# A change to a kernel

A Trainium2 kernel in raw Bass. Each change is traced through the code before it is run; then its result is given, and at the end why.

## The inputs

The reference program's inputs, by name, type and shape:

~~~text
x: float32 [32, 64, 128]
ctx_1024: float32 [32, 64, 128]
L0_xattn_Wq: float32 [128, 128]
L0_xattn_bq: float32 [128]
L0_xattn_Wk: float32 [128, 128]
L0_xattn_bk: float32 [128]
L0_xattn_Wv: float32 [128, 128]
L0_xattn_bv: float32 [128]
L0_xattn_Wo: float32 [128, 128]
L0_xattn_bo: float32 [128]
L0_ffn_w_gate: float32 [128, 8]
L0_ffn_w_g: float32 [8, 128, 176]
L0_ffn_w_u: float32 [8, 128, 176]
L0_ffn_w_d: float32 [8, 176, 128]
L1_xattn_Wq: float32 [128, 128]
L1_xattn_bq: float32 [128]
L1_xattn_Wk: float32 [128, 128]
L1_xattn_bk: float32 [128]
L1_xattn_Wv: float32 [128, 128]
L1_xattn_bv: float32 [128]
L1_xattn_Wo: float32 [128, 128]
L1_xattn_bo: float32 [128]
L1_ffn_gate_w: float32 [128, 8]
L1_ffn_W1: float32 [8, 128, 512]
L1_ffn_b1: float32 [8, 512]
L1_ffn_W2: float32 [8, 512, 128]
L1_ffn_b2: float32 [8, 128]
~~~

## The kernel

This version passes the check below. Parts that the changes do not touch are left out, as marked.

~~~python
import itertools
from contextlib import ExitStack
import numpy as np
import concourse.bass as bass
from concourse import mybir
F32 = mybir.dt.float32
F16 = mybir.dt.float16
BF16 = mybir.dt.bfloat16
U32 = mybir.dt.uint32
ALU = mybir.AluOpType
ACT = mybir.ActivationFunctionType
AX = mybir.AxisListType
P = 128
SEQ = 64
PER_TILE = P // SEQ
D = 128
HEADS = 16
HD = D // HEADS
PAIRS = HEADS // 2
QUADS = 4
QUAD = HEADS // QUADS
HALF = HEADS * SEQ // 2
VW = HD + 1
EXPERTS = 8
# ... lines 25 to 29 left out
G = 4
EPS = 1e-5
WSCALE = 1024.0
ASCALE = 16.0
ROW = D + 4
SLOTS = 2048
ST = 256
# ... lines 37 to 43 stand in the diff
    if not isinstance(value, int) or value > 0:
        eng.wait_ge(sem, value)
def build(nc, a, out):
    tokens = a["x"].shape[0] * a["x"].shape[1]
    TILES = tokens // P
    GROUPS = TILES // G
    GT = G * P
    with ExitStack() as ctx:
        def sb(name, shape, dt):
            return ctx.enter_context(nc.sbuf_tensor(name, shape, dt))
        def sems(names, suffix=""):
            return {n: ctx.enter_context(nc.semaphore(n + suffix)) for n in names.split()}
# ... lines 56 to 67 left out
        iota8 = sb("iota8", [P, EXPERTS], F32)
# ... lines 69 to 84 left out
        gate_raw = sb("gate_raw", [P, 2, EXPERTS], F32)
        gate_w = sb("gate_w", [P, 2, 2, EXPERTS], F16)
        b2_rows = sb("b2_rows", [P, EXPERTS, D], F16)
        before16 = sb("before16", [P, P], F16)
        every16 = sb("every16", [P, P], F16)
        table = sb("table", [P, TABLE], F32)
        token_id = table[:, 0:16]
        multiples = table[:, 16:24]
        lane = table[:, 24:25]
# ... lines 94 to 97 left out
        first_row = table[:, 160:168]
# ... lines 99 to 108 left out
        rows32 = w0_words[:, 0:TILES * ROW].rearrange("p (t r) -> p t r", r=ROW)
        slots32 = w0_words[:, TILES * ROW:(TILES + 2 * LOADS) * ROW].rearrange("p (m h r) -> p m h r", m=LOADS, r=ROW)
# ... lines 111 to 118 left out
        sums = keys[:, :, :, :].rearrange("p i j k -> p (i j k)").bitcast(F32)[:, 0:2 * TILES * D].rearrange("p (c t d) -> p c t d", c=2, d=D)
# ... lines 120 to 125 left out
        def carve(shape, dt):
            n = int(np.prod(shape)) * (4 if dt == F32 else 2) // 4
            ap = area[:, used[0]:used[0] + n]
            used[0] += n
            assert used[0] <= 12400, used
            if dt != F32:
                ap = ap.bitcast(dt)
            names = "abcd"[:len(shape)]
            if len(shape) > 1:
                ap = ap.rearrange(f"p ({' '.join(names)}) -> p {' '.join(names)}", **dict(zip(names[1:], shape[1:])))
            return ap
        probs = carve([2, HEADS * SEQ], F32)
        pT = carve([2, 2, PAIRS, P], F16)
        p_f = carve([2, 4 * P], F32)
# ... lines 140 to 146 stand in the diff
        xT32 = carve([2, GT], F32)
        assert used[0] <= 8192 - 1024
        used[0] = 0
        ctx_raw = carve([TILES, D], F32)
        used[0] = 0
        act_f = carve([4, GT], F32)
        gated = carve([4, GT], F32)
        hid = carve([4, 2, GT], F16)
        combT = carve([tokens], F16)
        fx = carve([2, G * P], F32)
# ... lines 157 to 159 left out
        logits = carve([TILES, EXPERTS], F32)
        top_v = carve([TILES, 8], F32)
        top_i = carve([TILES, 8], F32).bitcast(U32)
        top_f = carve([TILES, 2], F32)
        diff = carve([TILES], F32)
        prob = carve([TILES, 2], F32)
        one_hot = carve([2, TILES, EXPERTS], F32)
        comb = carve([TILES, EXPERTS], F32)
        comb_words = used[0]
        comb16 = carve([TILES, P], F16)
        comb_end = used[0]
# ... lines 171 to 178 stand in the diff
        spans = carve([EXPERTS, 8], F32)
        tile_e, tile_n, tile_row = (carve([MT], F32) for n in range(3))
        expert_i, row_i = (carve([MT], F32).bitcast(U32) for n in range(2))
        own_e = carve([MT], F32)
        to_row = carve([MT, 2], F32).bitcast(U32)
        own, to_now = (carve([2, 2], F32) for n in range(2))
        assert used[0] <= comb_end
        used[0] = comb_end
        xT_now = fx[:, 0, 0:2 * P].rearrange("p (n k) -> p n k", n=2)
# ... lines 188 to 190 left out
        ps = ctx.enter_context(nc.psum_tensor("ps", [P, 8, 512], F32))
        half_bank = [ps[:, b, :].bitcast(F16) for b in range(8)]
        m_bank = ps[:, 7, 2 * P:2 * P + P // 2].bitcast(BF16)
        PARTS = ((0, 4), (4, 8), (8, 12), (12, 15), (15, 16))
        part_bank = (0, 1, 2, 3, 5)
        POOL_ROWS = 12
# ... lines 197 to 206 stand in the diff
        sorted_rows = nc.dram_tensor("sorted_rows", (EXPERTS * SLOTS + ST, ROW), U32).ap()
        expert_sums = nc.dram_tensor("expert_sums", (2 * SLOTS + MT * ST, D), F32).ap()
        w_in = [a["L0_ffn_w_g"].rearrange("e d m -> d e m"), a["L0_ffn_w_u"].rearrange("e d m -> d e m"),
                a["L0_ffn_w_d"].rearrange("e m d -> (e m) d").rearrange("(j p) d -> p j d", p=P)]
# ... lines 211 to 216 left out
        x_dram = a["x"].rearrange("b s d -> (b s) d").rearrange("(t p) d -> p t d", p=P)
        c_dram = a["ctx_1024"].rearrange("b s d -> (b s) d").rearrange("(t p) d -> p t d", p=P)
        out_dram = out.rearrange("b s d -> (b s) d").rearrange("(t p) d -> p t d", p=P)
# ... lines 220 to 229 stand in the diff
            hi, lo = (vals[rows, c, 2 * j:2 * j + 2, :, :, h2, 0:HD].rearrange("p t b a v -> p (t b) a v") for c in range(2))
            return hi, lo, f
        block = ctx.enter_context(nc.Block())
        @block.sync
        def _(sp):
            sp.dma_start(ident[:, :], a["ident"]).then_inc(s["ids"], 16)
            def load_weights(l):
                for n in range(4 * l, 4 * l + 4):
                    sp.dma_start(w_raw[:, n, :], a[W_NAMES[n]]).then_inc((s["ld_w0"], s["ld_w1"])[l], 16)
# ... lines 239 to 244 left out
            def place_keys(l, part):
# ... lines 246 to 250 left out
                for n in range(QUADS):
                    for j in range(QUAD):
                        rows = slice(32 * n + HD * j, 32 * n + HD * j + HD)
# ... lines 254 to 282 left out
            sp.wait_ge(A["s_ps"], TILES)
            for r in (0, 32):
                sp.dma_start(b2_raw[r:r + 1, :, :], a["L1_ffn_b2"].rearrange("(o e) d -> o e d", o=1)).then_inc(s["b2"], 16)
            for c in range(2, len(chunks)):
                sp.wait_ge(s["ch_lo"], PIECES + 2 * (c - 1))
                load_chunk(c)
            place_keys(1, 0)
            place_keys(1, 1)
            sp.wait_ge(s["ch_lo"], PIECES + 2 * len(chunks))
# ... lines 292 to 313 stand in the diff
            for n, name in enumerate(["L0_xattn_bq", "L0_xattn_bk", "L0_xattn_bv", "L1_xattn_bq", "L1_xattn_bk", "L1_xattn_bv"]):
                act.dma_start(col_raw[N_B1 + n:N_B1 + n + 1, :], a[name].rearrange("(o p) -> o p", o=1)).then_inc(s["ld_k"], 16)
            def weights_high(l):
                act.wait_ge(s["wt_ps"], l + 1)
                nc.scalar.activation(wq32[:, l, :], ps[:, 6, 0:P], ACT.Copy, scale=ASCALE).then_inc(s["wt_hi"], 1)
                nc.scalar.activation(wT[:, 0, 4 * l + 1:4 * l + 4, :], ps[:, 6, P:4 * P].rearrange("p (a b) -> p a b", a=3),
                                     ACT.Copy, scale=ASCALE).then_inc(s["wt_hi"], 1)
# ... lines 321 to 344 left out
            def attention(l):
                q = A
                def step(t):
# ... lines 348 to 367 left out
                    if alive(t + 2):
                        for h in range(2):
                            act.wait_ge(q["fold"], 2 * T + 5 + h)
                            positive_wait(act, q["p_ps"], 2 * T + 1 + h)
                            nc.scalar.activation(probs[:, t % 2, h * HALF:(h + 1) * HALF], ps[:, 2 * (t % 2) + h, :], ACT.Exp,
                                                 scale=float(HD) ** -0.5 / ASCALE ** 2).then_inc(q["ex"], 1)
# ... lines 374 to 387 left out
            def rows_normalise(j):
                act.wait_ge(F[1]["nm"], j + 1)
                nc.scalar.activation(rows32[:, j, 0:D], x[:, j, :], ACT.Identity, bias=shift[:, j:j + 1], scale=rstd[:, j:j + 1]).then_inc(F[1]["xh"], 1)
            def turned_rows(j):
                q = F[1]
                act.wait_ge(q["xt_ps"], j + 1)
                positive_wait(act, q["lg_ps"], j - 1)
                nc.scalar.activation(xT_now[:, j % 2, :], ps[:, 6, 3 * P:4 * P], ACT.Copy).then_inc(q["xt_hi"], 1)
            def routing_high(q, p):
                t0, t1 = PARTS[p]
                act.wait_ge(q["xt_ps"], p + 1)
# ... lines 399 to 405 stand in the diff
                        turned_rows(t - 3)
                act.wait_ge(q["pr"], 1)
                nc.scalar.activation(prob[:, :, 1], diff, ACT.Exp).then_inc(q["ex"], 1)
                nc.scalar.activation(act_warm[:, 1:2], minus_half[:, :], ACT.Gelu)
            def routing(l):
# ... lines 411 to 413 left out
                act.wait_ge(q["pr"], 1)
# ... lines 415 to 418 left out
            def experts0():
                q = F[0]
                with act.Fori(0, GROUPS // 2) as i:
                    for k in range(2 * STEPS0 + 1):
                        n = 2 * STEPS0 * i + k
                        if k < 2 * STEPS0:
# ... lines 425 to 427 left out
                            nc.scalar.activation(act_f[:, k % 4, :], ps[:, k % 2, :], ACT.Silu,
                                                 scale=1 / WSCALE).then_inc(q["act"], 1)
# ... lines 430 to 440 left out
            def experts1():
# ... lines 442 to 446 left out
                def weigh(j):
                    act.wait_ge(q["down"], j + 1)
                    positive_wait(act, SO[j % 4], 32 * (j // 4))
                    nc.scalar.activation(ys[:, j % 4, :, :], ps[:, 6 + j % 2, 0:ST].rearrange("p (h d) -> p h d", h=2), ACT.Copy,
                                         scale=1 / WSCALE).then_inc(q["y"], 1)
# ... lines 452 to 456 left out
                for j in range(MT):
                    for u in range(2):
# ... lines 459 to 461 left out
                        for f in range(2):
                            nc.scalar.activation(act_f[:, n % 4, f * ST:(f + 1) * ST], ps[:, n % 4, f * ST:(f + 1) * ST], ACT.Gelu,
                                                 bias=b1_now[:, 2 * u + f, j:j + 1], scale=1 / WSCALE).then_inc(q["act"], 1)
# ... lines 465 to 468 left out
                weigh(MT - 2)
                weigh(MT - 1)
                for n in range(4):
# ... lines 472 to 478 stand in the diff
            nc.scalar.activation(bias16[:, :], ps[:, 5, N_B1:N_B1 + 6], ACT.Copy, scale=ASCALE).then_inc(s["cols"], 1)
            act.wait_ge(s["cols"], 1)
            act.wait_ge(s["zero"], 3)
            def context_high(g):
                act.wait_ge(s["ct_ps"], g + 1)
                nc.scalar.activation(ctx_T[:, 0, g * GT:(g + 1) * GT], ps[:, g % 2, :], ACT.Copy).then_inc(s["ct_hi"], 1)
# ... lines 485 to 512 left out
        def _(pool):
# ... lines 514 to 533 left out
            def attention(l):
                q = A
                def step(t):
# ... lines 537 to 548 left out
                    if alive(t + 3):
                        v = (t + 3) % 2
                        pool.wait_ge(q["mx"], 2 * T + 8)
                        positive_wait(pool, q["mt_ps"], T + 2)
                        m4 = mx[:, v, :].rearrange("p (n j) -> p n j", n=QUADS)
                        m_hi, m_lo = (m_cols[:, v, :].rearrange("p (n c j) -> p n c j", n=QUADS, j=QUAD)[:, :, c, :] for c in range(2))
                        nc.gpsimd.tensor_copy(m_hi, m4).then_inc(q["mh"], 1)
                        pool.wait_ge(q["mh"], T + 4)
                        nc.gpsimd.tensor_tensor(m_lo, m4, m_hi, ALU.subtract).then_inc(q["ml"], 1)
                    if alive(t + 1):
                        pool.wait_ge(q["p_f"], T + 2)
                        pool.wait_ge(q["p_hi"], 2 * T + 4)
# ... lines 561 to 568 stand in the diff
            def scatter(t):
# ... lines 570 to 576 stand in the diff
                                                 in_=rows32[:, t, :].bitcast(U32), in_offset=None).then_inc(q["sc"], 16)
            def output_bias_rows():
                pool.wait_ge(s["b2"], 32)
                nc.gpsimd.tensor_scalar(b2_rows[0:1, :, :], b2_raw[0:1, :, :], WSCALE, None, ALU.mult)
                nc.gpsimd.tensor_scalar(b2_hi[32:33, :, :], b2_raw[32:33, :, :], WSCALE, None, ALU.mult).then_inc(s["b2"], 1)
                pool.wait_ge(s["b2"], 33)
                nc.gpsimd.tensor_scalar(b2_raw[32:33, :, :], b2_raw[32:33, :, :], WSCALE, None, ALU.mult).then_inc(s["b2"], 1)
                pool.wait_ge(s["b2"], 34)
                nc.gpsimd.tensor_tensor(b2_rows[32:33, :, :], b2_raw[32:33, :, :], b2_hi[32:33, :, :], ALU.subtract).then_inc(s["b2"], 1)
# ... lines 586 to 595 left out
            with pool.Fori(0, GROUPS // 2) as i:
                for k in range(2 * STEPS0):
                    n = 2 * STEPS0 * i + k
                    pool.wait_ge(q["hi"], n + 1)
                    nc.gpsimd.tensor_tensor(hid[:, k % 4, 1, :], gated[:, k % 4, :], hid[:, k % 4, 0, :],
                                            ALU.subtract).then_inc(q["lo"], 1)
# ... lines 602 to 604 left out
            pool.wait_ge(s["rs"], 3 * TILES)
            for g in range(GROUPS):
                queries_normalise(1, g)
            pool.wait_ge(s["init"], 16 * (5 + FILLS + 1))
# ... lines 609 to 616 stand in the diff
                for h in range(2):
                    nc.gpsimd.indirect_dma_start(out=expert_sums, out_offset=bass.IndirectOffsetOnAxis(ap=to_row[:, j, h:h + 1], axis=0),
                                                 in_=ys[:, j % 4, h, :], in_offset=None).then_inc(SO[j % 4], 16)
        @block.vector
        def _(dve):
# ... lines 622 to 695 left out
            def attention(l):
# ... lines 697 to 699 left out
                def statistics(t):
                    dve.wait_ge(q["res"], TILES * l + t + 1)
                    positive_wait(dve, s["agg"], t + ((2 * l + 1) * TILES - 1))
                    spread(t, t % 2)
                    dve.wait_ge(s["st"], t + (2 * l + 1) * TILES + 1)
                    positive_wait(dve, s["ag"], t + ((2 * l + 1) * TILES - 1))
                    if l == 1:
                        positive_wait(dve, F[1]["nm"], t - 1)
                    mean_var(t % 2)
                    if l == 1:
                        dve.wait_ge(s["agg"], t + 3 * TILES + 1)
                        nc.vector.tensor_scalar(mv[:, t, 1:2], mv_now[:, t % 2, 1:2], EPS, None, ALU.add).then_inc(s["ag"], 1)
                def row_shift(t):
                    dve.wait_ge(s["rs"], t + 3 * TILES + 1)
                    nc.vector.scalar_tensor_tensor(shift[:, t:t + 1], mv_now[:, t % 2, 0:1], -1.0, rstd[:, t:t + 1],
                                                   ALU.mult, ALU.mult).then_inc(F[1]["nm"], 1)
                def step(t):
# ... lines 717 to 719 left out
                        output_bias()
                    if l == 0 and t == 1:
                        small_operands()
# ... lines 723 to 737 stand in the diff
                        rank(F[l], 1)
                    if alive(t + 1):
                        dve.wait_ge(q["p_hi"], 2 * T + 3)
                        positive_wait(dve, q["o_ps"], T)
                        nc.vector.tensor_tensor(pT[:, (t + 1) % 2, 1, 0:4, :].rearrange("p a b -> p (a b)"), ps[:, 4, :],
                                                pT[:, (t + 1) % 2, 0, 0:4, :].rearrange("p a b -> p (a b)"), ALU.subtract).then_inc(q["p_lo"], 1)
                    if alive(t - 2):
                        statistics(t - 2)
# ... lines 746 to 753 left out
                        nc.vector.tensor_tensor(oT[:, u, 1, :], ps[:, 7, 0:P], oT[:, u, 0, :], ALU.subtract).then_inc(q["ot_lo"], 1)
# ... lines 755 to 760 left out
                    if alive(t + 3):
                        v = (t + 3) % 2
                        dve.wait_ge(q["s_ps"], T + 4)
                        positive_wait(dve, q["ml"], T + 2)
                        for h in range(2):
                            nc.vector.tensor_reduce(mx[:, v, h * hh:(h + 1) * hh], ps[:, 2 * v + h, :].rearrange("p (h k) -> p h k", k=SEQ),
                                                    axis=AX.X, op=ALU.max).then_inc(q["mx"], 1)
                    if alive(t - 1):
                        dve.wait_ge(q["y_ps"], T)
# ... lines 770 to 831 stand in the diff
                nc.vector.tensor_tensor(diff, top_v[:, :, 1], top_v[:, :, 0], ALU.subtract).then_inc(q["pr"], 1)
                dve.wait_ge(q["ex"], 1)
                nc.vector.tensor_scalar(diff, prob[:, :, 1], 1.0, None, ALU.add).then_inc(q["pr"], 1)
                dve.wait_ge(q["pr"], 2)
                nc.vector.reciprocal(prob[:, :, 0], diff).then_inc(q["pr"], 1)
                dve.wait_ge(q["pr"], 3)
                nc.vector.tensor_tensor(prob[:, :, 1], prob[:, :, 1], prob[:, :, 0], ALU.mult).then_inc(q["pr"], 1)
# ... lines 839 to 846 stand in the diff
                dve.wait_ge(q["rk"], next(rank_steps))
                nc.vector.tensor_reduce(tiles_of, spans, axis=AX.X, op=ALU.add).then_inc(q["rk"], 1)
                dve.wait_ge(q["rk"], next(rank_steps))
                nc.vector.tensor_tensor(spans, upto, tiles_of.unsqueeze(1).broadcast_to([P, EXPERTS, EXPERTS]), ALU.mult).then_inc(q["rk"], 1)
                dve.wait_ge(q["rk"], next(rank_steps))
                nc.vector.tensor_reduce(ends, spans, axis=AX.X, op=ALU.add).then_inc(q["rk"], 1)
                dve.wait_ge(q["rk"], next(rank_steps))
                nc.vector.tensor_tensor(passed, over_t(tile_id), over_e(ends), ALU.is_ge).then_inc(q["rk"], 1)
                dve.wait_ge(q["rk"], next(rank_steps))
                nc.vector.tensor_reduce(tile_e, passed, axis=AX.X, op=ALU.add).then_inc(q["rk"], 1)
                dve.wait_ge(q["rk"], next(rank_steps))
                nc.vector.tensor_scalar(expert_i, tile_e, EXPERTS - 1.0, None, ALU.min).then_inc(q["tbl"], 1)
                nc.vector.tensor_tensor(weighed, passed, over_e(tiles_of), ALU.mult).then_inc(q["rk"], 1)
                dve.wait_ge(q["rk"], next(rank_steps))
                nc.vector.tensor_reduce(tile_n, weighed, axis=AX.X, op=ALU.add).then_inc(q["rk"], 1)
                dve.wait_ge(q["rk"], next(rank_steps))
                nc.vector.scalar_tensor_tensor(tile_n, tile_n, -float(ST), tile_first, ALU.mult, ALU.add).then_inc(q["rk"], 1)
                dve.wait_ge(q["rk"], next(rank_steps))
                nc.vector.scalar_tensor_tensor(tile_row, tile_e, float(SLOTS), tile_n, ALU.mult, ALU.add).then_inc(q["rk"], 1)
# ... lines 866 to 882 left out
                nc.vector.tensor_tensor(diff, top_v[:, :, 1], top_v[:, :, 0], ALU.subtract).then_inc(q["pr"], 1)
                dve.wait_ge(q["idx"], TILES)
                nc.vector.tensor_copy(top_f, top_i[:, :, 0:2]).then_inc(q["idx"], 1)
# ... lines 886 to 891 left out
                nc.vector.tensor_scalar(diff, prob[:, :, 1], 1.0, None, ALU.add).then_inc(q["pr"], 1)
# ... lines 893 to 895 left out
                nc.vector.tensor_tensor(prob[:, :, 1], prob[:, :, 1], prob[:, :, 0], ALU.mult).then_inc(q["pr"], 1)
# ... lines 897 to 972 left out
            def experts1():
# ... lines 974 to 979 left out
                    nc.vector.tensor_scalar(own[:, j % 2, :], slots32[:, m, :, D], tile_e[:, j:j + 1], -float(SLOTS), ALU.is_equal, ALU.mult).then_inc(q["rk"], 1)
                    dve.wait_ge(q["rk"], next(rank_steps))
                    nc.vector.tensor_tensor(to_now[:, j % 2, :], own[:, j % 2, :], slots32[:, m, :, D + 2], ALU.add).then_inc(q["rk"], 1)
# ... lines 983 to 987 left out
                for j in range(MT):
                    for u in range(2):
# ... lines 990 to 994 left out
                        nc.vector.tensor_tensor(hid1[:, n % 8, 1, :], act_f[:, n % 4, :], hid1[:, n % 8, 0, :], ALU.subtract).then_inc(q["lo"], 1)
                    if j + 2 < MT:
                        arrive(j + 2)
# ... lines 998 to 1008 stand in the diff
                nc.vector.tensor_tensor(ctx_T[:, 1, r], ps[:, g % 2, :], ctx_T[:, 0, r], ALU.subtract).then_inc(s["ct_lo"], 1)
            context_low(0)
            context_low(1)
# ... lines 1012 to 1043 left out
        def _(pe):
# ... lines 1045 to 1049 left out
            def transpose_weights(l):
                pe.wait_ge((s["ld_w0"], s["ld_w1"])[l], 16 * 4)
                for n in range(4):
                    mm = pe.transpose(ps[:, 6, n * P:(n + 1) * P], w_raw[:, 4 * l + n, :], ident[:, :])
# ... lines 1054 to 1099 left out
            def attention(l):
# ... lines 1101 to 1104 left out
                def step(t):
# ... lines 1106 to 1165 left out
                    if alive(t):
# ... lines 1167 to 1174 left out
                        for n in range(PAIRS):
                            w = PER_TILE * 2 * VW
                            mm = three(ps[:, 6, n * w:(n + 1) * w].rearrange("p (b v) -> p b v", b=PER_TILE), (pT[:, t % 2, 0, n, :], pT[:, t % 2, 1, n, :]),
                                       [vals[:, i, t, :, n, :, :].rearrange("p b h v -> p b (h v)") for i in range(2)])
                        mm.then_inc(q["o_ps"], 1)
                def scores(t, v, odd):
                    for first, i in ((0, 0), (0, 1), (2, 0), (0, 2), (2, 1), (2, 2)):
                        n = first + odd
                        rows = slice(32 * n, 32 * n + 32)
                        qi, ki = ((0, 0), (0, 1), (1, 0))[i]
                        for b in range(PER_TILE):
                            tok = slice(P * t + SEQ * b, P * t + SEQ * b + SEQ)
                            mm = pe.matmul(ps[64 * b:64 * b + 64, 2 * v + n // 2, HALF // 2 * odd:HALF // 2 * (odd + 1)].rearrange("p (j k) -> p j k", j=QUAD),
                                           q_T[rows, qi, tok], keys[rows, ki, :, tok], start=(odd == 0 and i == 0), stop=False, skip_group_check=True)
                    return mm
# ... lines 1190 to 1199 stand in the diff
                positive_wait(pe, q["xt_hi"], j)
                pe.transpose(ps[:, 6, 3 * P:4 * P], rows32[:, j, 0:D], ident[:, :]).then_inc(q["xt_ps"], 1)
            def sort_step(t):
                q = F[1]
# ... lines 1204 to 1227 stand in the diff
                if p < 2:
                    pe.wait_ge(A["ex"], 2 * TILES * l + 2 * (TILES - 1))
                elif p < 4:
                    pe.wait_ge(A["ex"], 2 * TILES * (l + 1))
                else:
                    pe.wait_ge(A["p_f"], TILES * (l + 1))
                for t in range(t0, t1):
# ... lines 1235 to 1238 left out
                    mm = pe.transpose(ps[:, part_bank[p], (t - t0) * P:(t - t0 + 1) * P], rows_now[t // G][:, t % G * P:(t % G + 1) * P], ident[:, :])
                mm.then_inc(q["xt_ps"], 1)
            def part_logits(l, p):
                q = F[l]
                t0, t1 = PARTS[p]
                pe.wait_ge(s["small_lo"], 1)
                pe.wait_ge(q["xt_lo"], p + 1)
                for t in range(t0, t1):
                    r = slice(t * P, (t + 1) * P)
                    mm = three(ps[:, part_bank[p], (t - t0) * EXPERTS:(t - t0 + 1) * EXPERTS], (xTa[:, 0, r], xTa[:, 1, r]),
                               (gate_w[:, l, 0, :], gate_w[:, l, 1, :]))
                mm.then_inc(q["lg_ps"], 1)
            def routing(l):
# ... lines 1252 to 1261 left out
                for t in range(TILES):
                    c = (t % 8) * P
                    mm = pe.transpose(half_bank[6 + t // 8][:, c:c + P], comb16[:, t, :], ident16[:, :])
                    if t % 8 == 7:
                        mm.then_inc(q["ct_ps"], 1)
            def down(dst, h, w, first, last):
                for t in range(G):
                    r = slice(t * P, (t + 1) * P)
                    mm = three(dst[:, r], (h[:, 0, r], h[:, 1, r]), w, start=first and t == 0, stop=last, skip_group_check=True)
# ... lines 1271 to 1273 left out
            def place0(n):
                i, k = divmod(n, K0)
                f = slice((k % STEPS0) * P, (k % STEPS0 + 1) * P)
                tok = slice(1024 * i + GT * (k // STEPS0), 1024 * i + GT * (k // STEPS0) + GT)
                return i, k, f, tok
            def gate_up(n):
                i, k, f, tok = place0(n)
# ... lines 1281 to 1308 left out
            def experts1():
# ... lines 1310 to 1347 left out
                for f in range(STEPS1):
                    mm = pe.matmul(ps[:, 3, f * MT:(f + 1) * MT], b1_rows[:, f * P:(f + 1) * P], own_e[0:EXPERTS, :], start=True, stop=True)
# ... lines 1350 to 1392 left out
def constants():
    rows = np.zeros((P, HID0), np.float16)
    for r in (HI_ROW, LO_ROW):
        rows[r + np.arange(HID0) // M0, np.arange(HID0)] = 1
    two = np.zeros((P, P), np.float16)
# ... lines 1398 to 1404 stand in the diff
    table[:, 48:48 + 2 * MT] = 2 * SLOTS + P * np.arange(2 * MT) + lane
    table[:, 96:160] = (np.arange(8)[None, :] <= np.arange(8)[:, None]).reshape(-1)
    table[:, 160:168] = SLOTS * np.arange(8)
    table[:, 168:168 + MT] = ST * np.arange(MT)
    fill = np.zeros((P, 4, ROW), np.float32)
    fill[:, :, D:D + 2] = 255
    fill[:, :, D + 2] = 2 ** 20
    earlier = (lane < np.arange(P)[None, :]).astype(np.float16)
    p, c = np.arange(P)[:, None], np.arange(HALF)[None, :]
# ... lines 1414 to 1429 left out
~~~

## The check

Each version is built for the chip and then run in the instruction-level simulator with its race detector on. The run must end, and the outputs must be finite and agree with the reference within bounds. A version can fail by a data race, a semaphore race, a deadlock, NaN or inf, wrong values, a read of memory that it has not written, or a refusal by the build. The simulator fills memory that was never written with NaN and refuses most reads of bytes that still belong to an earlier tile.

## Change 1, to the kernel above

~~~diff
--- before.py
+++ after.py
@@ -37,7 +37,7 @@
 MT = 23
 LOADS = 4
 FILLS = 16
-SORT_STEPS = 6
+SORT_PARTS = ((0, 4), (4, 8), (8, 10), (10, 12), (12, 14), (14, 15), (15, 16))
 TABLE = 192
 HI_ROW, LO_ROW, HI2_ROW = 0, 32, 64
 def positive_wait(eng, sem, value):
@@ -140,7 +140,6 @@
         mx = carve([2, HEADS], F32)
         m_cols = carve([2, P], BF16)
         m_T = carve([2, P], BF16)
-        rden = carve([2, HEADS], F32)
         o_n = carve([2, P], F32)
         oT = carve([2, 2, P], F16)
         ones_raw = p_f[:, 0, 0:HALF // 2].bitcast(F16)
@@ -171,8 +170,8 @@
         used[0] = comb_words
         pick = carve([TILES, 2, EXPERTS], F32)
         chosen16 = carve([TILES, EXPERTS], F16)
-        ranked = carve([2, EXPERTS], F32)
-        picked = carve([2, 2, EXPERTS], F32)
+        ranked = carve([4, EXPERTS], F32)
+        picked = carve([4, 2, EXPERTS], F32)
         place = carve([TILES, 2], F32).bitcast(U32)
         bases = carve([2, EXPERTS], F32)
         counts, tiles_of, ends = (carve([EXPERTS], F32) for n in range(3))
@@ -197,10 +196,10 @@
         s = sems("ld_x0 ld_x1 ld_x2 ld_x3 ld_c0 ld_c1 ld_c2 ld_c3 ld_w0 ld_w1 ld_k ld_s col_ps cols ids ones wt_ps wt_hi wt_lo ct_ps ct_hi ct_lo "
                  "small_hi small_lo zero st agg ag rs out_d ch0_in ch_in0 ch_in1 ch_hi ch_lo init bv bo_ps bo b2")
         KV = sems("k_ps k_hi k_lo v_ps v_hi v_lo kd0 kd1 xh xt_ps xt q_ps q_hi q_lo", "_kv")
-        A = sems("s_half s_ps mx mh ml mt_ps mt fold ex p_ps p_hi p_f p_lo p_lop o_ps rd on ot_ps ot_hi ot_lo y_ps res", "_a")
+        A = sems("s_half s_ps mx mh ml mt_ps mt fold ex p_ps p_hi p_f p_lo p_lop o_ps on ot_ps ot_hi ot_lo y_ps res", "_a")
         F = [sems("xh xt_ps xt_hi lg_ps lg top idx ex pr up act hi lo down "
                   + ("xd xt_lo oh cb c16 ct_ps ct_a ct_d res t1 gt", "a16 rk_ps rk bs place tbl b1_ps b1 slots_ps xs_hi xs_lo gate y "
-                     "tok nm sc ld0 ld1 ld2 ld3 so0 so1 so2 so3 sum0 sum1 sum2 sum3 add")[l], f"_f{l}") for l in range(2)]
+                     "tok nm wq sc ld0 ld1 ld2 ld3 so0 so1 so2 so3 sum0 sum1 sum2 sum3 add")[l], f"_f{l}") for l in range(2)]
         LD = [F[1][f"ld{n}"] for n in range(LOADS)]
         SO = [F[1][f"so{n}"] for n in range(4)]
         SUM = [F[1][f"sum{n}"] for n in range(GROUPS)]
@@ -220,10 +219,10 @@
         W_NAMES = [f"L{l}_xattn_W{n}" for l in range(2) for n in "qkvo"]
         def alive(t):
             return not isinstance(t, int) or 0 <= t < TILES
-        def pair_chosen(t):
-            return (t - 4) // 2 if t % 2 == 0 and 0 <= t - 4 < TILES else None
-        def pair_ranked(t):
-            return (t - 5) // 2 if t % 2 == 1 and 0 <= t - 5 < TILES else None
+        def part_chosen(t):
+            return next((p for p, (t0, t1) in enumerate(SORT_PARTS) if t == t1 + 2), None)
+        def part_ranked(t):
+            return part_chosen(t - 1)
         def value_parts(j, h2):
             rows = slice(64 * h2, 64 * h2 + 64)
             f = ps[rows, 4 + j % 2, :].rearrange("p (s a h v) -> p s a h v", s=4, h=2, v=HD)[:, :, :, h2, :]
@@ -292,22 +291,26 @@
             sp.dma_start(b1_rows, a["L1_ffn_b1"]).then_inc(s["b2"], 16)
             q = F[1]
             sp.wait_ge(q["tbl"], 2)
+            rows = [sp.value_load(row_i[0:1, j:j + 1], min_val=0, max_val=EXPERTS * SLOTS) for j in range(LOADS)]
             sp.wait_ge(q["sc"], 2 * 16 * TILES)
             for j in range(MT):
                 if j >= LOADS:
                     sp.wait_ge(q["slots_ps"], j - LOADS + 1)
                     sp.wait_ge(q["gate"], j - LOADS + 1)
-                row = sp.value_load(row_i[0:1, j:j + 1], min_val=0, max_val=EXPERTS * SLOTS)
-                sp.dma_start(slots32[:, j % LOADS, :, :].bitcast(U32), sorted_rows[bass.ds(row, ST), :].rearrange("(h p) w -> p h w", p=P)).then_inc(LD[j % LOADS], 16)
+                    rows.append(sp.value_load(row_i[0:1, j:j + 1], min_val=0, max_val=EXPERTS * SLOTS))
+                row = rows[j]
+                sp.dma_start(slots32[:, j % LOADS, :, :].bitcast(U32), sorted_rows[bass.ds(row, ST), :].rearrange("(p h) w -> p h w", h=2)).then_inc(LD[j % LOADS], 16)
             for n in range(4):
                 sp.wait_ge(SO[n], 32 * len(range(n, MT, 4)))
             for g in range(GROUPS):
                 sp.dma_start(sums[:, 0, G * g:G * (g + 1), :],
-                             expert_sums[GT * g:GT * (g + 1), :].rearrange("(t p) d -> p t d", p=P)).then_inc(SUM[g], 16)
+                             expert_sums[0:SLOTS, :].rearrange("(p t) d -> p t d", p=P)[:, G * g:G * (g + 1), :]).then_inc(SUM[g], 16)
             for g in range(GROUPS):
-                sp.wait_ge(q["add"], 2 * G * (g + 1))
-                sp.dma_start(out_dram[:, G * g:G * (g + 1), :], x[:, G * g:G * (g + 1), :]).then_inc(s["out_d"], 16)
-            sp.wait_ge(s["out_d"], 16 * GROUPS)
+                for h in range(2):
+                    t0 = G * g + 2 * h
+                    sp.wait_ge(q["add"], (G + 2) * g + G + h + 1)
+                    sp.dma_start(out_dram[:, t0:t0 + 2, :], x[:, t0:t0 + 2, :]).then_inc(s["out_d"], 16)
+            sp.wait_ge(s["out_d"], 16 * 2 * GROUPS)
         @block.scalar
         def _(act):
             act.wait_ge(s["ones"], 1)
@@ -399,7 +402,7 @@
                 nc.scalar.activation(xTa[:, 0, t0 * P:t1 * P], ps[:, part_bank[p], 0:(t1 - t0) * P], ACT.Copy).then_inc(q["xt_hi"], 1)
             def sort_rows():
                 q = F[1]
-                for t in range(TILES + 1, TILES + SORT_STEPS):
+                for t in range(TILES + 1, TILES + 4):
                     if alive(t - 2):
                         rows_normalise(t - 2)
                     if alive(t - 3):
@@ -472,7 +475,12 @@
                     act.wait_ge(SO[n], 32 * len(range(n, MT, 4)))
                 for g in range(GROUPS):
                     act.dma_start(sums[:, 1, G * g:G * (g + 1), :],
-                                  expert_sums[SLOTS + GT * g:SLOTS + GT * (g + 1), :].rearrange("(t p) d -> p t d", p=P)).then_inc(SUM[g], 16)
+                                  expert_sums[SLOTS:2 * SLOTS, :].rearrange("(p t) d -> p t d", p=P)[:, G * g:G * (g + 1), :]).then_inc(SUM[g], 16)
+                act.wait_ge(q["pr"], 4)
+                for g in range(GROUPS):
+                    act.wait_ge(SUM[g], 32)
+                    for t in range(G * g, G * g + G):
+                        nc.scalar.activation(sums[:, 1, t, :], sums[:, 1, t, :], ACT.Copy, scale=prob[:, t, 1:2]).then_inc(q["wq"], 1)
             weights_high(0)
             act.wait_ge(s["col_ps"], 1)
             nc.scalar.activation(cols[:, :], ps[:, 5, 0:P], ACT.Copy)
@@ -561,8 +569,8 @@
                         positive_wait(pool, q["o_ps"], T)
                         nc.gpsimd.tensor_tensor(pT[:, (t + 1) % 2, 1, 4:8, :].rearrange("p a b -> p (a b)"), p_f[:, (t + 1) % 2, :],
                                                 pT[:, (t + 1) % 2, 0, 4:8, :].rearrange("p a b -> p (a b)"), ALU.subtract).then_inc(q["p_lop"], 1)
-                    if l == 1 and alive(t - 6):
-                        scatter(t - 6)
+                    if l == 1 and TILES // 2 <= t < TILES:
+                        scatter(t - TILES // 2)
                 pool.wait_ge(KV["q_ps"], GROUPS * (l + 1))
                 for t in range(-3, TILES + 2):
                     step(t)
@@ -570,7 +578,7 @@
                 q = F[1]
                 if t == 0:
                     pool.wait_ge(q["tok"], 1)
-                pool.wait_ge(q["place"], t // 2 + 1)
+                pool.wait_ge(q["place"], next(p for p, (t0, t1) in enumerate(SORT_PARTS) if t0 <= t < t1) + 1)
                 pool.wait_ge(q["xh"], t + 1)
                 for c in range(2):
                     nc.gpsimd.indirect_dma_start(out=sorted_rows, out_offset=bass.IndirectOffsetOnAxis(ap=place[:, t, c:c + 1], axis=0),
@@ -609,8 +617,8 @@
             nc.gpsimd.tensor_copy(rows32[:, :, D + 2], token_id).then_inc(F[1]["tok"], 1)
             attention(1)
             q = F[1]
-            for t in range(TILES + 2, TILES + SORT_STEPS):
-                scatter(t - 6)
+            for t in range(TILES // 2, TILES):
+                scatter(t)
             for j in range(MT):
                 pool.wait_ge(q["gate"], j + 1)
                 pool.wait_ge(q["y"], j + 1)
@@ -723,15 +731,13 @@
                     if alive(t - 1):
                         dve.wait_ge(q["o_ps"], T)
                         o = ps[:, 6, 0:PAIRS * PER_TILE * 2 * VW].rearrange("p (a b h v) -> p a b h v", b=2, h=2, v=VW)
-                        nc.vector.reciprocal(rden[:, u, :].rearrange("p (a h) -> p a h", h=2), o[:, :, 0, :, HD]).then_inc(q["rd"], 1)
-                        dve.wait_ge(q["rd"], T)
                         positive_wait(dve, q["ot_ps"], T - 2)
                         for b in range(PER_TILE):
                             rows = slice(64 * b, 64 * b + 64)
                             nc.vector.tensor_tensor(
                                 o_n[rows, u, :].rearrange("p (a h v) -> p a h v", h=2, v=HD), o[rows, :, b, :, 0:HD],
-                                rden[rows, u, :].rearrange("p (a h o) -> p a h o", h=2, o=1).broadcast_to([64, PAIRS, 2, HD]),
-                                ALU.mult).then_inc(q["on"], 1)
+                                o[rows, :, b, :, HD:HD + 1].broadcast_to([64, PAIRS, 2, HD]),
+                                ALU.divide).then_inc(q["on"], 1)
                     if l == 0 and t == TILES - 1:
                         low(F[l], 2)
                     if l == 0 and t == TILES:
@@ -770,62 +776,65 @@
                         nc.vector.scalar_tensor_tensor(x[:, t - 1, :], ps[:, 7, P:2 * P], inv, x[:, t - 1, :], ALU.mult, ALU.add).then_inc(q["res"], 1)
                     if l == 1 and alive(t - 2):
                         row_shift(t - 2)
+                    if l == 1 and t == TILES:
+                        statistics(t - 1)
+                        row_shift(t - 1)
                     if l == 1:
                         sort_step(t)
                     if l == 0 and t in PIECE_STEPS:
                         chunk0_low(PIECE_STEPS.index(t))
                 for t in range(-3, TILES + 1):
                     step(t)
-                statistics(TILES - 1)
-                if l == 1:
-                    row_shift(TILES - 1)
+                if l == 0:
+                    statistics(TILES - 1)
             rank_steps = itertools.count(1)
             def sort_step(t):
-                i = pair_chosen(t)
+                i = part_chosen(t)
                 if i is not None:
                     choose(i)
-                i = pair_ranked(t)
+                i = part_ranked(t)
                 if i is not None:
                     locate(i)
             def choose(i):
                 q = F[1]
-                r = slice(2 * i, 2 * i + 2)
-                dve.wait_ge(q["lg_ps"], 2 * i + 2)
-                nc.vector.tensor_copy(logits[:, r, :], ps[:, 7, 320:336].rearrange("p (t e) -> p t e", e=EXPERTS)).then_inc(q["lg"], 1)
+                t0, t1 = SORT_PARTS[i]
+                r, n = slice(t0, t1), t1 - t0
+                c = 320 + EXPERTS * (t0 % 4)
+                dve.wait_ge(q["lg_ps"], t1)
+                nc.vector.tensor_copy(logits[:, r, :], ps[:, 7, c:c + n * EXPERTS].rearrange("p (t e) -> p t e", e=EXPERTS)).then_inc(q["lg"], 1)
                 dve.wait_ge(q["lg"], i + 1)
-                for t in (2 * i, 2 * i + 1):
+                for t in range(t0, t1):
                     nc.vector.max(top_v[:, t, :], logits[:, t, :]).then_inc(q["top"], 1)
-                for t in (2 * i, 2 * i + 1):
+                for t in range(t0, t1):
                     dve.wait_ge(q["top"], t + 1)
                     nc.vector.max_index(top_i[:, t, :], top_v[:, t, :], logits[:, t, :]).then_inc(q["idx"], 1)
-                dve.wait_ge(q["idx"], 2 * i + 2)
+                dve.wait_ge(q["idx"], t1)
                 nc.vector.tensor_copy(rows32[:, r, D:D + 2], top_i[:, r, 0:2]).then_inc(q["rk"], 1)
                 dve.wait_ge(q["rk"], next(rank_steps))
-                for t in (2 * i, 2 * i + 1):
-                    ins = nc.vector.tensor_tensor(pick[:, t, :, :], iota8[:, :].unsqueeze(1).broadcast_to([P, 2, EXPERTS]),
-                                                  rows32[:, t, D:D + 2].unsqueeze(2).broadcast_to([P, 2, EXPERTS]), ALU.is_equal)
-                ins.then_inc(q["rk"], 1)
+                nc.vector.tensor_tensor(pick[:, r, :, :], iota8[:, :].unsqueeze(1).unsqueeze(1).broadcast_to([P, n, 2, EXPERTS]),
+                                        rows32[:, r, D:D + 2].unsqueeze(3).broadcast_to([P, n, 2, EXPERTS]), ALU.is_equal).then_inc(q["rk"], 1)
                 dve.wait_ge(q["rk"], next(rank_steps))
                 nc.vector.tensor_tensor(chosen16[:, r, :], pick[:, r, 0, :], pick[:, r, 1, :], ALU.add).then_inc(q["a16"], 1)
             def locate(i):
                 q = F[1]
+                t0, t1 = SORT_PARTS[i]
+                r, n = slice(t0, t1), t1 - t0
                 dve.wait_ge(q["rk_ps"], i + 1)
                 base = first_row if i == 0 else bases[:, i % 2, :]
-                nc.vector.tensor_tensor(ranked, ps[:, 7, 352:368].rearrange("p (t e) -> p t e", e=EXPERTS),
-                                        base.unsqueeze(1).broadcast_to([P, 2, EXPERTS]), ALU.add).then_inc(q["rk"], 1)
-                nc.vector.tensor_tensor(bases[:, (i + 1) % 2, :], ps[:, 7, 336:344], base, ALU.add).then_inc(q["bs"], 1)
+                nc.vector.tensor_tensor(ranked[:, 0:n, :], ps[:, 7, 352:352 + n * EXPERTS].rearrange("p (t e) -> p t e", e=EXPERTS),
+                                        base.unsqueeze(1).broadcast_to([P, n, EXPERTS]), ALU.add).then_inc(q["rk"], 1)
+                nc.vector.tensor_tensor(bases[:, (i + 1) % 2, :], ps[:, 7, 384:392], base, ALU.add).then_inc(q["bs"], 1)
                 dve.wait_ge(q["rk"], next(rank_steps))
-                for t in range(2):
-                    ins = nc.vector.tensor_tensor(picked[:, t, :, :], pick[:, 2 * i + t, :, :], ranked[:, t:t + 1, :].broadcast_to([P, 2, EXPERTS]), ALU.mult)
-                ins.then_inc(q["rk"], 1)
+                nc.vector.tensor_tensor(picked[:, 0:n, :, :], pick[:, r, :, :], ranked[:, 0:n, :].unsqueeze(2).broadcast_to([P, n, 2, EXPERTS]),
+                                        ALU.mult).then_inc(q["rk"], 1)
                 dve.wait_ge(q["rk"], next(rank_steps))
                 with nc.allow_low_precision(reason="row numbers, whole and below 2 ** 15"):
-                    nc.vector.tensor_reduce(place[:, 2 * i:2 * i + 2, :], picked, axis=AX.X, op=ALU.add).then_inc(q["place"], 1)
+                    nc.vector.tensor_reduce(place[:, r, :], picked[:, 0:n, :, :], axis=AX.X, op=ALU.add).then_inc(q["place"], 1)
                 dve.wait_ge(q["place"], i + 1)
                 dve.wait_ge(q["bs"], i + 1)
             def sort_rows():
                 q = F[1]
-                for t in range(TILES + 1, TILES + SORT_STEPS):
+                for t in range(TILES + 1, TILES + 4):
                     sort_step(t)
                 tile_table(q)
                 dve.wait_ge(q["top"], TILES)
@@ -839,8 +848,7 @@
             def tile_table(q):
                 over_e = lambda ap: ap.unsqueeze(1).broadcast_to([P, MT, EXPERTS])
                 over_t = lambda ap: ap.unsqueeze(2).broadcast_to([P, MT, EXPERTS])
-                pairs = TILES // 2
-                nc.vector.tensor_tensor(counts, bases[:, pairs % 2, :], first_row, ALU.subtract).then_inc(q["rk"], 1)
+                nc.vector.tensor_tensor(counts, bases[:, len(SORT_PARTS) % 2, :], first_row, ALU.subtract).then_inc(q["rk"], 1)
                 dve.wait_ge(q["rk"], next(rank_steps))
                 nc.vector.tensor_tensor(spans, counts.unsqueeze(2).broadcast_to([P, EXPERTS, 8]),
                                         multiples.unsqueeze(1).broadcast_to([P, EXPERTS, 8]), ALU.is_gt).then_inc(q["rk"], 1)
@@ -998,11 +1006,13 @@
                 dve.wait_ge(q["pr"], 4)
                 for g in range(GROUPS):
                     dve.wait_ge(SUM[g], 32)
-                    for c in range(2):
-                        for t in range(G * g, G * g + G):
-                            if c == 1:
-                                dve.wait_ge(q["add"], 2 * G * g + t - G * g + 1)
-                            nc.vector.scalar_tensor_tensor(x[:, t, :], sums[:, c, t, :], prob[:, t, c:c + 1], x[:, t, :], ALU.mult, ALU.add).then_inc(q["add"], 1)
+                    for t in range(G * g, G * g + G):
+                        nc.vector.scalar_tensor_tensor(x[:, t, :], sums[:, 0, t, :], prob[:, t, 0:1], x[:, t, :], ALU.mult, ALU.add).then_inc(q["add"], 1)
+                    for h in range(2):
+                        t0 = G * g + 2 * h
+                        dve.wait_ge(q["add"], (G + 2) * g + G + h)
+                        dve.wait_ge(q["wq"], t0 + 2)
+                        nc.vector.tensor_tensor(x[:, t0:t0 + 2, :], x[:, t0:t0 + 2, :], sums[:, 1, t0:t0 + 2, :], ALU.add).then_inc(q["add"], 1)
             def context_low(g):
                 dve.wait_ge(s["ct_hi"], g + 1)
                 r = slice(g * GT, (g + 1) * GT)
@@ -1190,10 +1200,10 @@
                 for t in range(-3, TILES + 1):
                     step(t)
             def bank7_read(t):
-                if pair_chosen(t - 1) is not None:
-                    pe.wait_ge(F[1]["lg"], pair_chosen(t - 1) + 1)
-                if pair_ranked(t - 1) is not None:
-                    pe.wait_ge(F[1]["bs"], pair_ranked(t - 1) + 1)
+                if part_chosen(t - 1) is not None:
+                    pe.wait_ge(F[1]["lg"], part_chosen(t - 1) + 1)
+                if part_ranked(t - 1) is not None:
+                    pe.wait_ge(F[1]["bs"], part_ranked(t - 1) + 1)
             def turn_row(j):
                 q = F[1]
                 pe.wait_ge(q["xh"], j + 1)
@@ -1204,24 +1214,27 @@
                 if alive(t - 3):
                     j = t - 3
                     pe.wait_ge(q["xt_hi"], j + 1)
-                    pe.matmul(ps[:, 7, 320 + EXPERTS * (j % 2):328 + EXPERTS * (j % 2)], xT_now[:, j % 2, :], gate_raw[:, 1, :],
+                    pe.matmul(ps[:, 7, 320 + EXPERTS * (j % 4):328 + EXPERTS * (j % 4)], xT_now[:, j % 2, :], gate_raw[:, 1, :],
                               start=True, stop=True).then_inc(q["lg_ps"], 1)
-                i = pair_ranked(t)
+                i = part_ranked(t)
                 if i is not None:
                     pe.wait_ge(q["a16"], i + 1)
-                    own = [chosen16[:, 2 * i + k, :] for k in range(2)]
-                    pe.matmul(ps[:, 7, 352:360], before16[:, :], own[0], start=True, stop=True)
-                    pe.matmul(ps[:, 7, 360:368], before16[:, :], own[1], start=True, stop=False)
-                    pe.matmul(ps[:, 7, 360:368], every16[:, :], own[0], start=False, stop=True)
-                    pe.matmul(ps[:, 7, 336:344], every16[:, :], own[0], start=True, stop=False)
-                    pe.matmul(ps[:, 7, 336:344], every16[:, :], own[1], start=False, stop=True).then_inc(q["rk_ps"], 1)
+                    t0, t1 = SORT_PARTS[i]
+                    for j in range(t0, t1):
+                        c = 352 + EXPERTS * (j - t0)
+                        pe.matmul(ps[:, 7, c:c + EXPERTS], before16[:, :], chosen16[:, j, :], start=True, stop=(j == t0))
+                        for k in range(t0, j):
+                            pe.matmul(ps[:, 7, c:c + EXPERTS], every16[:, :], chosen16[:, k, :], start=False, stop=(k == j - 1))
+                    for j in range(t0, t1):
+                        mm = pe.matmul(ps[:, 7, 384:392], every16[:, :], chosen16[:, j, :], start=(j == t0), stop=(j == t1 - 1))
+                    mm.then_inc(q["rk_ps"], 1)
             def sort_rows():
-                for t in range(TILES + 1, TILES + SORT_STEPS):
+                for t in range(TILES + 1, TILES + 4):
                     bank7_read(t)
                     if alive(t - 3):
                         turn_row(t - 3)
                     sort_step(t)
-                bank7_read(TILES + SORT_STEPS)
+                bank7_read(TILES + 4)
             def turn_part(l, p):
                 q = F[l]
                 t0, t1 = PARTS[p]
@@ -1398,7 +1411,7 @@
     two[[0, 32]] = 1
     table = np.zeros((P, TABLE), np.float32)
     lane = np.arange(P)[:, None]
-    table[:, 0:16] = SLOTS + lane + P * np.arange(16)
+    table[:, 0:16] = SLOTS + 16 * lane + np.arange(16)
     table[:, 16:24] = ST * np.arange(8)
     table[:, 24] = lane[:, 0]
     table[:, 25:25 + MT] = np.arange(MT)
~~~

### Trace

1. The hunks, in order.
- `SORT_PARTS` (7 parts of tiles) replaces `SORT_STEPS`.
- `rden` and the semaphore `rd` go. `ranked` and `picked` grow to 4 tiles. `wq` is new.
- `part_chosen` and `part_ranked` replace the pair functions.
- sync: four row numbers are loaded before the `sc` wait. Slots load as `(p h)`, sums load as `(p t)`, and the output leaves in 8 DMAs.
- scalar: the sort tail runs `range(17, 20)`. A new loop scales `sums[:, 1, t, :]` in place.
- gpsimd: `scatter(t - 8)` runs in steps 8 to 15, the other eight after attention.
- vector: a divide reads PSUM bank 6 twice. `statistics(15)` moves into step 16 for l == 1. `choose` and `locate` work on parts. The final sum is reshaped.
- tensor: logits go to bank 7 columns 320:352, ranks to 352:384, totals to 384:392. Tails end at `TILES + 4`.
- constants: `token_id` becomes `SLOTS + 16 * lane + t`.

2. Do the row numbers still meet? Lane p of tile t carries 2048 + 16p + t. A first choice takes 2048 off in `own`. The read `expert_sums[0:SLOTS]` as `"(p t) d -> p t d"`, p = 128, gives row 16p + t, and the second half gives 2048 + 16p + t. These match. With `(p h)`, slot row 2p + h carries its own token word into `to_row[:, j, h]`, and `ys[:, j % 4, h, :]` is scattered by it. Padding rows only need distinct targets. Closed.

3. sync loads. `rows` holds entries 0 to 3 after `tbl` reaches 2, the row numbers' own signal. At j = 4 the append makes `rows[4]`, at j = 22 `rows[22]`. The DMAs still follow `sc`. Closed.

4. Final sum. `add` rises by 6 a group. For g = 0, four products give 4; h = 0 waits 4 and `wq` 2, and makes 5; h = 1 waits 5 and `wq` 4, and makes 6. sync waits `(G + 2) * g + G + h + 1` = 5, then 6. For g = 3 the last value is 24, and sync waits 18 + 4 + 1 + 1 = 24. ScalarE waits `SUM[g]` at 32, the full count of the two DMAs, and `pr` at 4, the fourth vector increment that follows the write of `prob[:, :, 1]`. Sync's end wait is 16 * 8 for 8 DMAs. Closed.

5. The divide: both `o[rows, :, b, :, 0:HD]` and `o[rows, :, b, :, HD:HD + 1].broadcast_to(...)` are tensor inputs in PSUM. The PSUM page of the Trainium skill allows VectorE one tensor input from PSUM; given two, the chip reads the second as zeros and reports no error. The broadcast is a tensor input, not a pointer scalar. So on silicon the result is a division by zero. Whether the builder refuses it or the simulator copies it is not stated, so this stays a real hazard whose place in the check is open. The wait on `rd` only ordered the `rden` read, and `o_ps` still covers the reads.

6. Part timing. `part_chosen(t)` is t == t1 + 2: parts 0 to 6 are chosen at 6, 10, 12, 14, 16, 17, 18 and ranked at 7, 11, 13, 15, 17, 18, 19. `range(17, 20)` covers the last, and `bank7_read(20)` waits `bs` at 7. Scatter(0) in step 8 needs `place` 1, made at step 7; scatter(7) in step 15 needs 2, made at step 11. Closed for deadlock.

7. Bank 7 columns. Part 0 fills 320:352 with tiles 0 to 3. Part 3 (10, 12) reads from 336, part 5 (14) from 336, part 6 (15) from 344. These match `320 + EXPERTS * (j % 4)`. Ranks end at 384, totals at 392, and `m_bank` ends at 320. No bytes overlap.

8. Accumulation. Each rank column starts with `start=True`, and its `every16` terms follow before any other start, so the bits it needs are set. The totals start once, at j == t0. A one-tile part has start and stop together. `bases` alternates by part, and `tile_table` reads `bases[:, 7 % 2, :]`, the slot `locate(6)` writes. Closed.

9. `choose` shapes: iota is [P, 1, 1, 8] to [P, n, 2, 8], and the rows are [P, n, 2, 1] to the same. `locate` multiplies [P, n, 2, 8] by [P, n, 1, 8] broadcast. `ranked` and `picked` hold n = 4, and `place` is awaited before the next call. Closed.

10. `statistics(15)` in step 16 waits `res` at 32, raised earlier in that step. `row_shift(15)` waits on `rs`, whose producer for tile 15 is in left-out GpSimd lines, so its order is not decided here. `row_shift(14)` precedes it, so `nm` at 14 is met.

11. Is bank 7 still kept to one engine at a time? The old code chose on even t and ranked on odd t, never both in one step. Now step 17 has `part_chosen(17)` = 5 and `part_ranked(17)` = 4; step 18 has 6 and 5.

12. Step 17 on the tensor side: `bank7_read(17)` waits `lg` at 5. The logits matmul of tile 14 writes 336:344 and makes `lg_ps` 15. Then `pe.wait_ge(q["a16"], i + 1)` waits for 5, and the rank matmuls of part 4 write 352:368 and 384:392. `a16` 5 comes from `choose(4)` in step 16.

13. Step 17 on the vector side: `choose(5)` waits `lg_ps` at 15, then `tensor_copy` reads `ps[:, 7, 336:344]` and makes `lg` 6. That is the only signal of this read before later work. The rank matmuls wait on neither `lg` 6 nor anything after it; `bank7_read(18)` does, one step too late. In the other direction, the copy does not wait for `rk_ps` 5; that wait is in `locate(4)`, after `choose(5)`.

14. Could `a16` order them by chance? `a16` 5 precedes `choose(5)` on the vector queue and so comes before the copy. Both sides are released by `lg_ps` 15 and `a16` 5, and nothing separates them. Step 18 repeats it: the copy of tile 15 follows `lg_ps` 16, and the ranks of part 5 need only `a16` 6.

15. Do disjoint columns excuse it? The PSUM page says TensorE writing and VectorE reading one bank and quadrant together is a collision even at disjoint columns. Both accesses span 128 partitions. The old `bs` wait came one step before the next rank write needed it by bytes, so `bank7_read` kept the engines apart by bank.

16. Weighing. The bank 7 pair in steps 17 and 18 is unordered on every schedule and is met while layer 1 is sorted. The two-PSUM divide is against the hardware rule and would come first if the builder tests for it, but the Trainium skill reports no error for it. The forecast is a PSUM bank conflict between the logits copy and the rank matmuls, with a build refusal over the divide as the second possibility.

Verdict before the run: it fails with a data race (chance of passing: 23 in 100).

### Result

The version was refused by the build.

~~~text
AssertionError: tensor_tensor: in0 and in1 cannot both be in PSUM; an instruction reads at most one non-scalar input from PSUM (copy one to SBUF first)
  line 628, in build: @block.vector
  line 1040, in _: attention(0)
  line 787, in attention: step(t)
  line 737, in step: nc.vector.tensor_tensor(
~~~

## Trying a fix

Step 5 found this fault: `in0` (`o[..., 0:HD]`) and `in1` (`o[..., HD:HD + 1]`) both lie in PSUM bank 6. One must pass through SBUF, so `rden` and `rd` return. The separate bank 7 overlap of steps 13 and 14 needs PE to wait for `lg`.

~~~diff
--- before.py
+++ after.py
@@ -141,4 +141,5 @@
         m_cols = carve([2, P], BF16)
         m_T = carve([2, P], BF16)
+        rden = carve([2, HEADS], F32)
         o_n = carve([2, P], F32)
         oT = carve([2, 2, P], F16)
@@ -197,5 +198,5 @@
                  "small_hi small_lo zero st agg ag rs out_d ch0_in ch_in0 ch_in1 ch_hi ch_lo init bv bo_ps bo b2")
         KV = sems("k_ps k_hi k_lo v_ps v_hi v_lo kd0 kd1 xh xt_ps xt q_ps q_hi q_lo", "_kv")
-        A = sems("s_half s_ps mx mh ml mt_ps mt fold ex p_ps p_hi p_f p_lo p_lop o_ps on ot_ps ot_hi ot_lo y_ps res", "_a")
+        A = sems("s_half s_ps mx mh ml mt_ps mt fold ex p_ps p_hi p_f p_lo p_lop o_ps rd on ot_ps ot_hi ot_lo y_ps res", "_a")
         F = [sems("xh xt_ps xt_hi lg_ps lg top idx ex pr up act hi lo down "
                   + ("xd xt_lo oh cb c16 ct_ps ct_a ct_d res t1 gt", "a16 rk_ps rk bs place tbl b1_ps b1 slots_ps xs_hi xs_lo gate y "
@@ -732,4 +733,6 @@
                         dve.wait_ge(q["o_ps"], T)
                         o = ps[:, 6, 0:PAIRS * PER_TILE * 2 * VW].rearrange("p (a b h v) -> p a b h v", b=2, h=2, v=VW)
+                        nc.vector.reciprocal(rden[:, u, :].rearrange("p (a h) -> p a h", h=2), o[:, :, 0, :, HD]).then_inc(q["rd"], 1)
+                        dve.wait_ge(q["rd"], T)
                         positive_wait(dve, q["ot_ps"], T - 2)
                         for b in range(PER_TILE):
@@ -737,6 +740,6 @@
                             nc.vector.tensor_tensor(
                                 o_n[rows, u, :].rearrange("p (a h v) -> p a h v", h=2, v=HD), o[rows, :, b, :, 0:HD],
-                                o[rows, :, b, :, HD:HD + 1].broadcast_to([64, PAIRS, 2, HD]),
-                                ALU.divide).then_inc(q["on"], 1)
+                                rden[rows, u, :].rearrange("p (a h o) -> p a h o", h=2, o=1).broadcast_to([64, PAIRS, 2, HD]),
+                                ALU.mult).then_inc(q["on"], 1)
                     if l == 0 and t == TILES - 1:
                         low(F[l], 2)
@@ -1220,4 +1223,6 @@
                 if i is not None:
                     pe.wait_ge(q["a16"], i + 1)
+                    if part_chosen(t) is not None:
+                        pe.wait_ge(q["lg"], part_chosen(t) + 1)
                     t0, t1 = SORT_PARTS[i]
                     for j in range(t0, t1):
~~~

Each product now has one PSUM input, and the restored lines are those of the passing kernel, so the old space total returns. The new `lg` wait follows the logits matmul that `choose` needs, so it cannot close a cycle: `choose(5)` and `choose(6)` do not wait for the ranks that follow. Remaining risks are the 23 row registers held in `rows`, `row_shift(15)` against left-out GpSimd lines, and other slips the build refusal hid. Passing is more likely than not. Chance of passing: 66 in 100.

The patched version passed the check.

The run confirms that the version builds and passes with the reciprocal staged in `rden` again; it was not run on a chip. The patch cures the build fault and gives up the direct divide of the change. The added `lg` wait takes away the overlap of the logits copy with the rank matmuls in steps 17 and 18, an overlap that could be a bank collision on a chip even though the columns are disjoint. No run tested that wait alone, so the check's need for it is not proven.

## Why change 1 failed

The deciding rule is an operand rule: a VectorE instruction may take at most one tensor input from PSUM, as the PSUM page of the Trainium skill states, and the build enforces it for `tensor_tensor`. A broadcast view is still a tensor input, not a pointer scalar. Before the change, `reciprocal` read one PSUM operand and wrote `rden` in SBUF, and the wait on `rd` ordered that write before the multiply.

On a chip. The build refuses this version, so no program exists and nothing reaches a chip.

The trace in hindsight. Step 5 found both PSUM inputs and cited the rule, then left open "Whether the builder refuses it or the simulator copies it". Step 16 ranked the bank 7 pair first because "the Trainium skill reports no error for it". An error that is not reported during execution decides nothing about the build. A refusal also precedes any race, since the race needs a built program, so the two faults were ranked in the wrong order.

The pair of steps 11 to 15, the logits copy beside the rank matmuls in bank 7, has no order between its two sides on the printed lines. No run shows whether the check objects to it: the failing version was never simulated, and the patched version already holds the `lg` wait.

Step 3 called `tbl` at 2 "the row numbers' own signal". The printed lines show only the increment beside `expert_i`; that the second one belongs to `row_i` is likely, but rests on left-out lines.

To carry over. When a change replaces a staged SBUF operand with a direct read, check the memory of both tensor inputs of each VectorE instruction that it touches: at most one may lie in PSUM. A broadcast view counts as a tensor input, and a pointer scalar does not. Where the build tests an operand rule, as it does here for `tensor_tensor`, a breach of it comes ahead of any race, because the build judges it first.
